# A change to a kernel

A Trainium2 kernel in raw Bass. Each change is traced through the code before it is run; then its result is given, and at the end why.

## The inputs

From the reference program:

~~~python
kernel_name = 'mk_adaln_d1_jaxref_r8_9651f8'
~~~

The reference program's inputs, by name, type and shape:

~~~text
L0_attn_x: float32 [16, 256, 128]
L0_attn_Wq: float32 [128, 128]
L0_attn_bq: float32 [128]
L0_attn_Wk: float32 [128, 128]
L0_attn_bk: float32 [128]
L0_attn_Wv: float32 [128, 128]
L0_attn_bv: float32 [128]
L0_attn_Wo: float32 [128, 128]
L0_attn_bo: float32 [128]
L0_attn_W1: float32 [128, 512]
L0_attn_b1: float32 [512]
L0_attn_W2: float32 [512, 128]
L0_attn_b2: float32 [128]
L0_attn_g1: float32 [128]
L0_attn_beta1: float32 [128]
L0_attn_g2: float32 [128]
L0_attn_beta2: float32 [128]
L0_ffn_W_r: float32 [128, 128]
L0_ffn_W_k: float32 [128, 128]
L0_ffn_W_v: float32 [128, 128]
L0_ffn_mu_r: float32 [128]
L0_ffn_mu_k: float32 [128]
L0_c: float32 [16, 128]
L0_wmod: float32 [128, 768]
~~~

## The kernel

This version passes the check below. Parts that the changes do not touch are left out, as marked.

~~~python
from contextlib import ExitStack
import numpy as np
import concourse.bass as bass
from concourse import mybir
F32 = mybir.dt.float32
ALU = mybir.AluOpType
ACT = mybir.ActivationFunctionType
S, L, D = 16, 256, 128
NC = L // 128
H, DH = 16, 8
FF = 4
EPS_ATTN = 1e-6
EPS_LN = 1e-5
WARM = 6
G1, BETA1, MU, B1, BQ, B2, G2, BETA2, BO, COLS = (S + i for i in (0, 1, 2, 4, 8, 9, 10, 11, 12, 15))
CA, CB, SAMCA, SB, MOVE, KEEP, FIRST, SHIFT, ROW, KINDS = 0, 1, 2, 3, 4, 6, 8, 10, 11, 12
G_ROW, GB_ROW, GATE_ROW = range(3)
R_W, K_W = range(2)
DIRECT = 2
BV_PARTS = ((2, 8), (8, 16))
GM_PARTS = ((0, 2), (2, 6), (6, 11), (11, 16))
X_PARTS = ((0, 1), (1, 2), (2, 4), (4, 8), (8, 16))
LAST = S - 1
def build(nc, a, out, scratch):
    with ExitStack() as ctx:
        def sb(name, shape, dt=F32):
            return ctx.enter_context(nc.sbuf_tensor(name, shape, dt))
        def sem(name):
            return ctx.enter_context(nc.semaphore(name))
        banks = [ctx.enter_context(nc.psum_tensor(f"bank{i}", [128, 512], F32)) for i in range(8)]
# ... lines 31 to 54 left out
        raw_mod = sb("raw_mod", [128, 4 * S])
        warm = sb("warm", [128, 128])
        mod_rows = sb("mod_rows", [S, 3, D])
        bv_rows = sb("bv_rows", [S, D])
# ... lines 59 to 103 left out
        NORMS = ("n1", "ny", "z", "n3", "end")
# ... lines 105 to 121 left out
        cols_mm, bv_mm, bias_mm, b1_mm = map(sem, ("cols_mm", "bv_mm", "bias_mm", "b1_mm"))
        bq_mm, bq_ok, b1_ok = map(sem, ("bq_mm", "bq_ok", "b1_ok"))
        bias_rows_ok, kb_ok = sem("bias_rows_ok"), sem("kb_ok")
        cols_ok, bv_ok = sem("cols_ok"), sem("bv_ok")
# ... lines 126 to 149 left out
        def chunked(bank):
            return bank[:, 0:NC * D].rearrange("p (c d) -> p c d", c=NC)
        def steps(step):
            for t in range(S + 1):
                step(t)
        def live(s):
            return 0 <= s < S
        def draining(t):
            return t >= S
        def part_of(parts, s):
            return next(i for i, (first, end) in enumerate(parts) if first <= s < end)
        def gate_tile(s):
            return wv_gate[s % 4]
        def attention_bank(s):
            return banks[1] if s == LAST else banks[3]
        def hidden_bank(t):
            return banks[3] if draining(t) else banks[2] if t in (2, 3) else banks[6]
        def wait_x(eng, s):
            i = part_of(X_PARTS, s)
            if s < 4 or s == X_PARTS[i][0]:
                eng.wait_ge(x_in[i], 16)
        def need(eng, signal, count, most=S):
            count = min(count, most)
            if count > 0:
                eng.wait_ge(signal, count)
# ... lines 175 to 177 left out
            def load_x(i):
                first, end = X_PARTS[i]
                sp.dma_start(x_all[:, NC * first:NC * end, :], x_dram[:, NC * first:NC * end, :]).then_inc(x_in[i], 16)
# ... lines 181 to 189 left out
            def load_bv(i):
                first, end = BV_PARTS[i]
                sp.dma_start(bv_row[:, first:end, :],
                             scratch["bv"][first:end, :].unsqueeze(0).broadcast_to([128, end - first, D])).then_inc(bv_in[i], 16)
            def load_gm(i):
                first, end = GM_PARTS[i]
                sp.dma_start(gm_rows[:, first:end, :, :],
                             scratch["rows"][first:end, :, :].unsqueeze(0).broadcast_to([128, end - first, 3, D])).then_inc(
                                 gm_in[i], 16)
# ... lines 199 to 221 left out
        def _(act):
# ... lines 223 to 230 left out
            def n1_part(s, c):
                return nc.scalar.activation(n1[s % 2][:, c, :], x_all[:, NC * s + c, :], ACT.Identity,
                                            scale=rstd_n1[s % 2][:, c:c + 1], bias=shift_n1[s % 2][:, c:c + 1])
# ... lines 234 to 248 left out
            def raw_columns(i):
                act.wait_ge(cols_mm, 2 + i)
                k = 2 - 2 * i
                nc.scalar.activation(raw_mod[:, :].rearrange("p (k s) -> p k s", k=4)[:, k:k + 2, :],
                                     banks[1][:, :].rearrange("p (k r) -> p k r", k=4)[:, k:k + 2, 0:S],
                                     ACT.Copy).then_inc(raw_ok, 1)
            def mod_col(kind, s):
                return modT[:, kind, s:s + 1]
            def attention_turned(s):
                need(act, attT_mm, s + 1)
                nc.scalar.activation(attT[:, :], banks[0][:, 0:L], ACT.Copy).then_inc(attT_ok, 1)
            def keep_first(s):
                nc.scalar.activation(keepT[:, :, 0:1], modT[:, FIRST:FIRST + 2, s:s + 1], ACT.Copy)
            def keep(i, s):
                nc.scalar.activation(keepT[:, i, 1:L], banks[2][:, 0:L - 1], ACT.Identity, scale=mod_col(KEEP + i, s),
                                     bias=mod_col(SB, s)).then_inc((keep_ok, keepk_ok)[i], 1)
            def h_turned(s):
                need(act, y_mm, s - 1)
                need(act, hT_mm, s + 1)
                nc.scalar.activation(hT[s % 2][:, :], banks[0][:, 0:L], ACT.Identity, scale=mod_col(CA, s),
                                     bias=mod_col(SHIFT, s)).then_inc(hT_ok, 1)
            def x1_turned(s):
                need(act, x1T_mm, s + 1)
                nc.scalar.activation(x1T[:, :], banks[7][:, 0:L], ACT.Identity, scale=cols[:, G1:G1 + 1],
                                     bias=beta1_b2[:, :]).then_inc(x1T_ok, 1)
            def k_exponent(s):
                if s == 0:
                    act.wait_ge(k_mm, 1)
                need(act, kb_ok, s)
                source = kb[:, :, :] if s else chunked(banks[4])
                nc.scalar.activation(exp_k[:, :, :], source, ACT.Exp, bias=neg1[:, :]).then_inc(expk_ok, 1)
            def q_exponent(s):
                need(act, q_ok, s)
                need(act, q_mm, s + 1)
                nc.scalar.activation(exp_q[:, :], banks[5][:, 0:L], ACT.Exp, bias=bq_col[:, :])
            def q_relu():
                nc.scalar.activation(relu_q[:, :], banks[5][:, 0:L], ACT.Relu, bias=bq_col[:, :]).then_inc(expq_ok, 1)
            def hidden_out(s, f):
                if f % 2 == 0:
                    need(act, (w1a_mm, w1b_mm)[f // 2], s + 1)
                bank = hidden_bank(s + 2) if f >= 2 else banks[7]
                last = nc.scalar.activation(hid[:, f, :], bank[:, f % 2 * L:(f % 2 + 1) * L], ACT.Relu, bias=b1_cols[:, f:f + 1])
                if f % 2:
                    last.then_inc((hida_ok, hidb_ok)[f // 2], 1)
            def state_out(s):
                need(act, aks_mm, s + 1)
                nc.scalar.activation(a_sb[:, :], banks[3][:, 0:D], ACT.Copy).then_inc(a_ok, 1)
            def weights_of(s):
                act.wait_ge(wvo_loaded, 16)
                need(act, wvp_ok, s - 1 - DIRECT)
                nc.scalar.activation(wv_mod[s % 2][:, :], wv, ACT.Copy, scale=mod_col(CA, s)).then_inc(wvm_ok, 1)
            def first_steps():
                act.wait_ge(hT_mm, 1)
                nc.scalar.activation(hT[0][:, :], banks[0][:, 0:L], ACT.Identity, scale=mod_col(CA, 0),
                                     bias=shift_first[:, :]).then_inc(hT_ok, 1)
                n1_part(0, 1).then_inc(n1_ok, 1)
                k_exponent(0)
                act.wait_ge(bq_ok, 1)
                q_exponent(0)
                q_relu()
                state_out(0)
                act.wait_ge(cols_ok, 5)
                h_turned(1)
                raw_columns(0)
                k_exponent(1)
                q_exponent(1)
                raw_columns(1)
                attention_turned(0)
                state_out(1)
                q_relu()
                weights_of(2)
                h_turned(2)
                act.wait_ge(gates_turned, 1)
                nc.scalar.activation(mod_rows[:, :, :], banks[2][0:S, D:4 * D].rearrange("p (k d) -> p k d", k=3),
                                     ACT.Copy).then_inc(rows_ok, 1)
                q_exponent(2)
                q_relu()
                attention_turned(1)
                x1_turned(0)
                k_exponent(2)
                act.wait_ge(b1_ok, 1)
                for f in range(FF):
                    hidden_out(0, f)
                state_out(2)
                take_n1(3)
                weights_of(3)
            def step(t):
                sa, sb_, sd, sc = t, t - 1, t - 2, t - 4
                if t < 3:
                    if t == 0:
                        first_steps()
                    return
                if live(t):
                    h_turned(sa)
                x1_turned(sd)
                if live(t - 4):
                    need(act, mix_ok, sc)
                    need(act, h2T_mm, sc + 1)
                    if sc == 0:
                        act.wait_ge(shift_cols, 2)
                    keep_first(sc)
                    keep(R_W, sc)
                    keep(K_W, sc)
                if live(t):
                    k_exponent(sa)
                    q_exponent(sa)
                    q_relu()
                if draining(t):
                    hidden_out(sd, 0)
                    attention_turned(sb_)
                else:
                    attention_turned(sb_)
                    hidden_out(sd, 0)
                for f in range(1, FF):
                    hidden_out(sd, f)
                if live(t):
                    state_out(sa)
# ... lines 366 to 387 left out
            def squared_relu(bank, relu, square, part, relu_signal, signal, count):
                nc.scalar.activation(relu[:, part], bank[:, part], ACT.Relu).then_inc(relu_signal, 1)
                act.wait_ge(relu_signal, count)
                nc.scalar.activation(square[:, part], relu[:, part], ACT.Square).then_inc(signal, 1)
# ... lines 392 to 396 left out
            def hidden_of_last(f):
                act.wait_ge((w1a_mm, w1b_mm)[f // 2], S + f % 2)
                nc.scalar.activation(hid[:, f, :], banks[(7, 3, 0, 4)[f]][:, 0:L], ACT.Relu,
                                     bias=b1_cols[:, f:f + 1]).then_inc(hid_last, 1)
            def h2_of(s, tile, signal):
                act.wait_ge(h2T_mm, s + 1)
                nc.scalar.activation(tile[:, 1:1 + L], banks[2][:, 0:L], ACT.Identity, scale=mod_col(CB, s),
                                     bias=mod_col(SB, s)).then_inc(signal, 1)
            for f in range(FF):
                hidden_of_last(f)
            act.wait_ge(mixw_ok, 5)
            h2_of(s13, h2[2], h2_13_ok)
            act.wait_ge(shift_ok, LAST - 1)
            for c in range(NC):
                last = nc.scalar.activation(n3[:, c, :], x2[s14 % 3][:, c, :], ACT.Identity, scale=rstd["n3"][:, c:c + 1],
                                            bias=shift_n3[:, c:c + 1])
            last.then_inc(n3_ok, 1)
            act.wait_ge(kk_mm, s13 + 1)
            squared_relu(banks[0], relu_k, ksqT, whole, reluk_ok, ksq_ok, s13 + 1)
            h2_of(s14, h2[0], h2_ok[0])
            act.wait_ge(r_mm, s13 + 1)
            act.wait_ge(prod_ok, s13)
            nc.scalar.activation(tanh_r[:, :, :], chunked(banks[4]), ACT.Tanh, scale=0.5).then_inc(tanh_ok, 1)
            def h2_of_last(c):
                act.wait_ge(h2T_last[c], 1)
                nc.scalar.activation(h2[1][:, 1 + c * 128:1 + (c + 1) * 128], banks[(7, 3)[c]][:, 0:128], ACT.Identity,
                                     scale=mod_col(CB, LAST), bias=mod_col(SB, LAST)).then_inc(h2_ok[1], 1)
            def squared_relu_of_last(c):
                act.wait_ge(kk_last[c], 1)
                squared_relu(banks[(0, 2)[c]], relu_last, ksq_last, (c0, c1)[c], relu_last_ok[c], ksq_last_ok[c], 1)
            def tanh_of_last(c):
                act.wait_ge(r_last[c], 1)
                nc.scalar.activation(tanh_last[:, c, :], banks[(4, 1)[c]][:, c * D:(c + 1) * D], ACT.Tanh,
                                     scale=0.5).then_inc(tanh_last_ok[c], 1)
            h2_of_last(0)
            act.wait_ge(kk_mm, s14 + 1)
            act.wait_ge(v_mm, s13 + 1)
            squared_relu(banks[0], relu_k, ksqT, whole, reluk_ok, ksq_ok, s14 + 1)
            act.wait_ge(r_mm, s14 + 1)
            act.wait_ge(prod_ok, s14)
            nc.scalar.activation(tanh_r[:, :, :], chunked(banks[4]), ACT.Tanh, scale=0.5).then_inc(tanh_ok, 1)
            h2_of_last(1)
            squared_relu_of_last(0)
            tanh_of_last(0)
            squared_relu_of_last(1)
            tanh_of_last(1)
            act.wait_ge(out_last_ok[1], 1)
            act.dma_start(out_dram[LAST, :, 1, :], out_last[:, 1, :]).then_inc(stored_last[1], 16)
        @block.gpsimd
        def _(pool):
            nc.gpsimd.memset(one_pair[:, :], 1.0).then_inc(const_pool, 1)
            nc.gpsimd.memset(ident[:, :], 0.0).then_inc(const_pool, 1)
            headmask = mask[:, 0:D].rearrange("p (h d) -> p h d", h=H)
            nc.gpsimd.memset(mask[:, 0:D], 1.0).then_inc(const_pool, 1)
            pool.wait_ge(const_pool, 3)
            nc.gpsimd.affine_select(out=ident[:, :], in_=ident[:, :], compare_op=ALU.not_equal, fill=1.0, base=0,
                                    pattern=[[-1, 128]], channel_multiplier=1).then_inc(const_pool, 1)
            nc.gpsimd.affine_select(out=headmask, in_=headmask, compare_op=ALU.is_ge, fill=0.0,
                                    base=0, pattern=[[-DH, H], [0, DH]], channel_multiplier=1).then_inc(const_pool, 1)
            pool.wait_ge(const_pool, 5)
            nc.gpsimd.affine_select(out=headmask, in_=headmask, compare_op=ALU.is_ge, fill=0.0,
                                    base=DH - 1, pattern=[[DH, H], [0, DH]], channel_multiplier=-1).then_inc(const_pool, 1)
            for p in range(2):
                nc.gpsimd.memset(wv_plus[p][:, D:D + H], 1.0 / 128).then_inc(const_pool, 1)
            pool.wait_ge(const_pool, 6)
            nc.gpsimd.tensor_copy(mask[:, D:D + H], headmask[:, :, 0]).then_inc(const_pool, 1)
            pool.wait_ge(const_dve, 4)
            def norm_scale(name, count):
                need(pool, mv_ok[name], count)
                nc.gpsimd.tensor_tensor(vare[name][:, :], mv[name][:, :, 1], eps[:, :], ALU.add).then_inc(vare_ok[name], 1)
                need(pool, vare_ok[name], count)
                dest = rstd_n1[(count - 1) % 2] if name == "n1" else rstd[name]
                if name == "n1":
                    need(pool, n1_ok, count - 2)
                if name == "n3":
                    need(pool, n3_ok, count - 1)
                nc.gpsimd.tensor_tensor(dest[:, :], vare[name][:, :], power[:, :], ALU.pow).then_inc(rstd_ok[name], 1)
            def first_scale(s):
                norm_scale("n1", s + 1)
                need(pool, rstd_ok["n1"], s + 1)
                nc.gpsimd.tensor_tensor(mean_r[:, :], mv["n1"][:, :, 0], rstd_n1[s % 2][:, :], ALU.mult).then_inc(mean_ok, 1)
                need(pool, mean_ok, s + 1)
                nc.gpsimd.tensor_tensor(shift_n1[s % 2][:, :], one_pair[:, :], mean_r[:, :], ALU.subtract).then_inc(shift_n1_ok, 1)
            def plus_row(s):
# ... lines 481 to 485 left out
                nc.gpsimd.tensor_tensor(wv_plus[s % 2][:, 0:D], wv_mod[s % 2][:, :], bv_row[:, s, :], ALU.add).then_inc(wvp_ok, 1)
            first_scale(0)
            def gate_parts():
                raw = raw_mod[:, 2 * S:4 * S].rearrange("p (k s) -> p k s", k=2)
                pool.wait_ge(raw_ok, 1)
                nc.gpsimd.tensor_scalar(gate_sign[:, :, :], raw, 0.0, 0.5, ALU.is_ge, ALU.subtract).then_inc(gate_ok, 1)
                pool.wait_ge(gate_ok, 1)
                nc.gpsimd.tensor_tensor(gate_size[:, :, :], gate_sign[:, :, :], raw, ALU.mult).then_inc(gate_ok, 1)
                pool.wait_ge(gate_ok, 2)
                nc.gpsimd.tensor_scalar(gate_pos[:, :, :], gate_size[:, :, :], 0.125, 4.0, ALU.max, ALU.mult).then_inc(gate_ok, 1)
            def gate_columns():
                pool.wait_ge(gate_ok, 3)
                nc.gpsimd.tensor_tensor(gates[:, :, :], gate_sign[:, :, :], gate_pos[:, :, :], ALU.mult).then_inc(gate_ok, 1)
                pool.wait_ge(gate_ok, 4)
                pool.wait_ge(cols_loaded, 16)
                nc.gpsimd.tensor_tensor(gate_cols[:, G_ROW:GB_ROW + 1, :], gates[:, 0:1, :].broadcast_to([128, 2, S]),
                                        cols[:, G2:G2 + 2].unsqueeze(2).broadcast_to([128, 2, S]), ALU.mult)
                nc.gpsimd.tensor_scalar(gate_cols[:, GATE_ROW, :], gates[:, 1, :], 0.5, None, ALU.mult).then_inc(gate_ok, 1)
            def gate_weights(s):
                need(pool, v_mm, s - 3)
                pool.wait_ge(gm_in[part_of(GM_PARTS, s)], 16)
                nc.gpsimd.tensor_tensor(gate_tile(s)[:, :], wvT, gm_rows[:, s, GATE_ROW, :], ALU.mult).then_inc(wvg_ok, 1)
            def x_plus_shift(s, tile):
                pool.wait_ge(gm_in[part_of(GM_PARTS, s)], 16)
                nc.gpsimd.tensor_tensor(tile[:, :, :], x_all[:, NC * s:NC * (s + 1), :],
                                        gm_rows[:, s, GB_ROW:GB_ROW + 1, :].broadcast_to([128, NC, D]),
                                        ALU.add).then_inc(xb_ok, 1)
            def take_out(s):
                need(pool, stored[s % 2], 16 * (s // 2), 16 * S)
                need(pool, prod_ok, s + 1)
                nc.gpsimd.tensor_tensor(out_sb[s % 2][:, :, :], x2[s % 3][:, :, :], prod[:, :, :], ALU.add).then_inc(out_ok, 1)
            def mixing_weights():
                pool.wait_ge(mix_loaded, 16)
                pool.wait_ge(cols_loaded, 16)
                nc.gpsimd.tensor_tensor(mix_now[:, :, :], mix_w[:, 0:2, :],
                                        cols[:, MU:MU + 2].unsqueeze(2).broadcast_to([128, 2, D]), ALU.mult).then_inc(mixw_ok, 1)
                pool.wait_ge(mixw_ok, 1)
                nc.gpsimd.tensor_tensor(mix_prev[:, :, :], mix_w[:, 0:2, :], mix_now[:, :, :],
                                        ALU.subtract).then_inc(mixw_ok, 1)
                for i in range(3):
                    nc.gpsimd.memset(h2[i][:, 0:1], 0.0).then_inc(mixw_ok, 1)
            def first_steps():
                first_scale(1)
                gate_parts()
                first_scale(2)
                gate_columns()
                norm_scale("ny", 1)
                mixing_weights()
                plus_row(2)
                first_scale(3)
                norm_scale("ny", 2)
                plus_row(3)
                x_plus_shift(0, xb)
                norm_scale("z", 1)
            def step(t):
                sa, sb_, sd, sp_, sc = t, t - 1, t - 2, t - 3, t - 4
                if t < 3:
                    if t == 0:
                        first_steps()
                    return
                if t == 3:
                    first_scale(4)
                if live(t - 4) and t < S:
                    if sc == 0:
                        pool.wait_ge(mix_loaded, 16)
                    gate_weights(sc)
                y_first = t == S
                if y_first:
                    gate_weights(LAST)
                    need(pool, x2_ok, sd)
                    x_plus_shift(sd, xb)
                    norm_scale("ny", sb_ + 1)
                if live(t - 3):
                    norm_scale("n3", sp_ + 1)
                if live(t - 1) and not y_first:
                    norm_scale("ny", sb_ + 1)
                if live(t + 2):
                    first_scale(sa + 2)
                if DIRECT <= t + 1 < S:
                    plus_row(t + 1)
                if live(t - 2) and t < S:
# ... lines 567 to 579 left out
            def tail_scale(name, part, count):
                pool.wait_ge(vare_last, count)
                nc.gpsimd.tensor_tensor(rstd[name][:, part], vare[name][:, part], power[:, part],
                                        ALU.pow).then_inc(rstd_ok[name], 1)
# ... lines 584 to 594 left out
        def _(dve):
            nc.vector.memset(warm[:, :], 1.0).then_inc(warm_ok, 1)
            nc.vector.memset(neg1[:, :], -1.0).then_inc(const_dve, 1)
            nc.vector.memset(bk_pad[:, :], 0.0).then_inc(pad_ok, 1)
# ... lines 599 to 603 left out
            def norm_stats(name, source):
                for c in range(NC):
                    ins = nc.vector.bn_stats(stats[name][:, c, :], source(c))
                ins.then_inc(stats_ok[name], 1)
            def norm_mv(name, count=None):
                if count is not None:
                    dve.wait_ge(const_dve, 1)
                    need(dve, stats_ok[name], count)
                for c in range(NC):
                    ins = nc.vector.bn_aggr(mv[name][:, c, :], stats[name][:, c, :])
                ins.then_inc(mv_ok[name], 1)
# ... lines 615 to 621 left out
            def x_chunk(t):
                return lambda c: x_all[:, NC * t + c, :]
# ... lines 624 to 631 left out
            dve.wait_ge(bq_mm, 1)
            nc.vector.tensor_tensor(bq_col[:, :], cols[:, BQ:BQ + 1], banks[7][:, 0:1], ALU.subtract).then_inc(bq_ok, 1)
            def n1_chunk(s, c):
                dve.wait_ge(shift_n1_ok, s + 1)
                return nc.vector.tensor_scalar(n1[s % 2][:, c, :], x_all[:, NC * s + c, :], rstd_n1[s % 2][:, c:c + 1],
                                               shift_n1[s % 2][:, c:c + 1], ALU.mult, ALU.add)
# ... lines 638 to 647 left out
            def direct_weights(s):
                dve.wait_ge(direct_mm, s + 1)
                dve.wait_ge(wvo_loaded, 16)
                nc.vector.scalar_tensor_tensor(wv_plus[s][:, 0:D], wv, modT[:, CA, s:s + 1], banks[2][:, s * D:(s + 1) * D],
                                               ALU.mult, ALU.add).then_inc(direct_ok, 1)
            def second_columns():
                dve.wait_ge(raw_ok, 2)
                nc.vector.tensor_scalar(modT[:, CB, :], raw_mod[:, 0:S], 1.0, None, ALU.add)
                nc.vector.tensor_copy(modT[:, SB, :], raw_mod[:, S:2 * S]).then_inc(cols_ok, 1)
# ... lines 657 to 666 left out
            def take_n3(t):
                sp_ = t - 3
                need(dve, h2T_mm, sp_)
                normalise("n3", n3, lambda c: x2[(t - 3) % 3][:, c, :], sp_ + 1, n3_ok)
            def shift_of_n3(s):
                need(dve, rstd_ok["n3"], s + 1)
                need(dve, n3_ok, min(s, LAST - 2))
                nc.vector.scalar_tensor_tensor(shift_n3[:, :], mv["n3"][:, :, 0], -1.0, rstd["n3"][:, :], ALU.mult,
                                               ALU.mult).then_inc(shift_ok, 1)
# ... lines 676 to 707 left out
            def mix_half(i, s):
                need(dve, (keep_ok, keepk_ok)[i], s + 1)
                nc.vector.scalar_tensor_tensor(mixT[:, i, :], banks[2][:, 0:L], modT[:, MOVE + i, s:s + 1],
                                               keepT[:, i, :], ALU.mult, ALU.add).then_inc((mix_ok, mixk_ok)[i], 1)
            y = chunked(banks[1])
            def u_of(s):
                return attention_bank(s)[:, 0:NC * (D + H)].rearrange("p (c e) -> p c e", c=NC)
            def q_elu(s):
                need(dve, expq_ok, s + 1)
                nc.vector.scalar_tensor_tensor(qT[:, :], exp_q[:, :], 1.0, relu_q[:, :], ALU.min, ALU.add).then_inc(q_ok, 1)
            def k_elu(s):
                need(dve, expk_ok, s + 1)
                plain = kb[:, :, :] if s else chunked(banks[4])
                nc.vector.scalar_tensor_tensor(k_sb[:, :, :], exp_k[:, :, :], 1.0, plain, ALU.min, ALU.max).then_inc(k_ok, 1)
            def k_biased(s):
                need(dve, k_mm, s + 1)
                need(dve, bias_rows_ok, 1)
                nc.vector.tensor_tensor(kb[:, :, :], chunked(banks[4]), bias_rows[:, :].unsqueeze(1).broadcast_to([128, NC, D]),
                                        ALU.add).then_inc(kb_ok, 1)
            def denominators(s):
                need(dve, u_mm, s + 1)
                nc.vector.tensor_scalar(den[:, :, :], u_of(s)[:, :, D:D + H], EPS_ATTN, None, ALU.add).then_inc(den_ok, 1)
            def reciprocals(s):
                need(dve, den_ok, s + 1)
                nc.vector.reciprocal(rden[:, :, :], den[:, :, :]).then_inc(rden_ok, 1)
            def attention(s):
                need(dve, rden_ok, s + 1)
                for c in range(NC):
                    last = nc.vector.tensor_tensor(att[:, c, :].rearrange("p (h d) -> p h d", h=H),
                                                   u_of(s)[:, c, 0:D].rearrange("p (h d) -> p h d", h=H),
                                                   rden[:, c, :].unsqueeze(2).broadcast_to([128, H, DH]), ALU.mult)
                last.then_inc(att_ok, 1)
            def masked_state(s):
                need(dve, kv_mm, s + 1)
                need(dve, u_mm, s)
                nc.vector.tensor_tensor(kvs[:, :], banks[3][:, 0:D + H], mask[:, :], ALU.mult).then_inc(kvs_ok, 1)
            def x_stats(s):
                wait_x(dve, s)
                norm_stats("n1", x_chunk(s))
            def x_mv(s):
                need(dve, mean_ok, s)
                norm_mv("n1", s + 1)
            def y_stats(s):
                need(dve, y_mm, s + 1)
                norm_stats("ny", lambda c: y[:, c, :])
            def y_norm(s):
                normalise("ny", ny, lambda c: y[:, c, :], s + 1, ny_ok)
            def first_steps():
                x_stats(1)
                x_mv(1)
                dve.wait_ge(bv_loaded, 16)
                dve.wait_ge(bv_mm, 1)
                nc.vector.scalar_tensor_tensor(bv_rows[:, :], bv_bias[:, :], 1.0 / 128, banks[6][0:S, 2 * D:3 * D], ALU.mult,
                                               ALU.add).then_inc(bv_ok, 1)
                k_elu(0)
                direct_weights(0)
                dve.wait_ge(hT_mm, 1)
                n1_chunk(1, 0)
                n1_chunk(1, 1).then_inc(n1_ok, 1)
                q_elu(0)
                dve.wait_ge(const_pool, 9)
                masked_state(0)
                x_stats(2)
                denominators(0)
                reciprocals(0)
                k_biased(1)
                attention(0)
                x_mv(2)
                k_elu(1)
                direct_weights(1)
                need(dve, aks_mm, 1)
                n1_chunk(2, 0)
                n1_chunk(2, 1).then_inc(n1_ok, 1)
                q_elu(1)
                masked_state(1)
                y_stats(0)
                norm_mv("ny", 1)
                denominators(1)
                reciprocals(1)
                attention(1)
                y_norm(0)
                k_biased(2)
                dve.wait_ge(b1_mm, 1)
                nc.vector.tensor_tensor(b1_cols[:, :], cols[:, B1:B1 + FF], banks[6][:, 0:FF], ALU.subtract).then_inc(b1_ok, 1)
                x_stats(3)
                x_mv(3)
                k_elu(2)
                q_elu(2)
                y_stats(1)
                norm_mv("ny", 2)
                second_columns()
                shift_columns()
                y_norm(1)
                masked_state(2)
                x_stats(4)
                x_mv(4)
            def step(t):
                sa, sb_, sd, sp_, sc = t, t - 1, t - 2, t - 3, t - 4
                x2_p = x2[(t - 3) % 3]
                if t < 3:
                    if t == 0:
                        first_steps()
                    return
                step_end(t - 1)
                if live(t):
                    centred(sp_)
                    denominators(sb_)
                    reciprocals(sb_)
                    k_biased(sa)
                    attention(sb_)
                    if live(t - 4):
                        mix_half(K_W, sc)
                    k_elu(sa)
                    middle(sp_)
                    need(dve, x2_ok, sp_ + 1)
                    norm_stats("n3", lambda c: x2_p[:, c, :])
                    if live(t - 4):
                        mix_half(R_W, sc)
                    norm_mv("n3", sp_ + 1)
                    y_stats(sb_)
                    q_elu(sa)
                    norm_mv("ny", sb_ + 1)
                    if live(t + 2):
                        x_stats(t + 2)
                        x_mv(t + 2)
                    masked_state(sa)
                    shift_of_n3(sp_)
                    y_norm(sb_)
                    return
                denominators(sb_)
                reciprocals(sb_)
                attention(sb_)
                mix_half(K_W, sc)
                mix_half(R_W, sc)
                centred(sp_)
                middle(sp_)
                y_stats(sb_)
                norm_mv("ny", sb_ + 1)
                need(dve, x2_ok, sp_ + 1)
                norm_stats("n3", lambda c: x2_p[:, c, :])
                norm_mv("n3", sp_ + 1)
                y_norm(sb_)
                gated(sc)
                take_n3(t)
            steps(step)
            s13, s14 = LAST - 2, LAST - 1
            def stats_of(name, source, c):
                nc.vector.bn_stats(stats[name][:, c, :], source).then_inc(stats_ok[name], 1)
            def mv_of(name, c, count):
                dve.wait_ge(stats_ok[name], count)
                nc.vector.bn_aggr(mv[name][:, c, :], stats[name][:, c, :]).then_inc(mv_ok[name], 1)
            def vare_of(name, part, count):
                dve.wait_ge(mv_ok[name], count)
                nc.vector.tensor_scalar(vare[name][:, part], mv[name][:, part, 1], EPS_LN, None, ALU.add).then_inc(vare_last, 1)
            def z_of_last(c):
                return banks[(6, 1)[c]][:, c * D:(c + 1) * D]
            def z_norm_of_last(c):
                dve.wait_ge(z_last[c], 1)
                stats_of("z", z_of_last(c), c)
                mv_of("z", c, S + c)
                vare_of("z", slice(c, c + 1), S + c)
            def centred_last(c):
                nc.vector.scalar_tensor_tensor(z1[:, c, :], z_of_last(c), mv["z"][:, c, 0:1], gm_rows[:, LAST, G_ROW, :],
                                               ALU.subtract, ALU.mult).then_inc(z1_ok, 1)
# ... lines 872 to 877 left out
            def n3_norm_of_last(c):
                dve.wait_ge(x2_last[c], 1)
                stats_of("end", x2_end[:, c, :], c)
                mv_of("end", c, 1 + c)
                vare_of("end", slice(c, c + 1), 1 + c)
            def n3_of_last(c):
                dve.wait_ge(rstd_ok["end"], 1 + c)
                nc.vector.tensor_scalar(n3_end[:, c, :], x2_end[:, c, :], mv["end"][:, c, 0:1], rstd["end"][:, c:c + 1],
                                        ALU.subtract, ALU.mult).then_inc(n3_last[c], 1)
# ... lines 887 to 892 left out
            def out_of_last(c):
                dve.wait_ge(prod_last_ok[c], 1)
                nc.vector.tensor_tensor(out_last[:, c, :], x2_end[:, c, :], prod_last[:, c, :],
                                        ALU.add).then_inc(out_last_ok[c], 1)
            z = chunked(banks[6])
            dve.wait_ge(z_mm, LAST)
            norm_stats("z", lambda c: z[:, c, :])
            norm_mv("z", LAST)
            vare_of("z", slice(0, NC), LAST)
            centred(s14)
            middle(s14)
            dve.wait_ge(x2_ok, LAST)
            norm_stats("n3", lambda c: x2[s14 % 3][:, c, :])
            norm_mv("n3", LAST)
            vare_of("n3", slice(0, NC), LAST)
            z_norm_of_last(0)
            centred_last(0)
            shift_of_n3(s14)
            z_norm_of_last(1)
            middle_last(0)
            n3_norm_of_last(0)
            centred_last(1)
            middle_last(1)
            n3_of_last(0)
            n3_norm_of_last(1)
            gated(s13)
            n3_of_last(1)
            gated(s14)
            gated_last(0)
            out_of_last(0)
            gated_last(1)
            out_of_last(1)
        @block.tensor
        def _(pe):
            pe.wait_ge(warm_ok, 1)
            def keep_warm(count):
                for _ in range(count):
                    nc.tensor.matmul(banks[7][:, 0:128], warm[:, :], warm[:, :], start=True, stop=True)
            keep_warm(WARM)
            def modulation_columns(bank, chunks, first=0):
                for i, chunk in enumerate(chunks, first):
                    last = nc.tensor.matmul(bank[:, i * 128:(i + 1) * 128], wmod[:, chunk * D:(chunk + 1) * D],
                                            siluT[:, :].unsqueeze(1).broadcast_to([128, 128 // S, S]), start=True, stop=True)
                return last
            pe.wait_ge(kq_loaded, 16)
            pe.wait_ge(cols_loaded, 16)
            nc.tensor.matmul(banks[7][:, 0:D], wq, cols[:, BO:BO + 1].broadcast_to([128, 128]), start=True,
                             stop=True).then_inc(bq_mm, 1)
            nc.tensor.matmul(banks[6][:, D:2 * D], cols[:, BO:BO + 1].broadcast_to([128, 128]), wk, start=True, stop=False)
            pe.wait_ge(const_dve, 5)
            pe.wait_ge(bias_loaded, 16)
            nc.tensor.matmul(banks[6][:, D:2 * D], neg_row[:, :], bk_pad[:, :], start=False, stop=True).then_inc(bias_mm, 1)
            pe.wait_ge(silu_ok, 2)
            pe.wait_ge(wmod_loaded[0], 16)
            modulation_columns(banks[1], (1, 0)).then_inc(cols_mm, 1)
            def second_modulation(chunks, first):
                pe.wait_ge(wmod_loaded[1], 16)
                pe.wait_ge(cols_ok, 4)
                modulation_columns(banks[1], chunks, first).then_inc(cols_mm, 1)
            def turn_gates():
                pe.wait_ge(gate_ok, 5)
                pe.wait_ge(direct_ok, DIRECT)
                for i in range(3):
                    last = nc.tensor.transpose(banks[2][0:S, (1 + i) * D:(2 + i) * D], gate_cols[:, i, :], ident[:, :])
                last.then_inc(gates_turned, 1)
            def hidden_bias(f0, f1):
                for f in range(f0, f1):
                    last = nc.tensor.matmul(banks[6][:, f:f + 1], w1[:, f * 128:(f + 1) * 128], cols[:, B2:B2 + 1],
                                            start=True, stop=True)
                if f1 == FF:
                    last.then_inc(b1_mm, 1)
            def bv_product():
                pe.wait_ge(cols_ok, 4)
                pe.wait_ge(wvo_loaded, 16)
                nc.tensor.matmul(banks[6][0:S, 2 * D:3 * D], modT[:, ROW, :], wv, start=True, stop=True).then_inc(bv_mm, 1)
            def direct_row(s):
                pe.wait_ge(bv_ok, 1)
                nc.tensor.matmul(banks[2][:, s * D:(s + 1) * D], ident[0:S, s:s + 1].broadcast_to([S, 128]), bv_rows[:, :],
                                 start=True, stop=True).then_inc(direct_mm, 1)
            def transpose_in(bank, tile, signal):
                for c in range(NC):
                    last = nc.tensor.transpose(bank[:, c * 128:(c + 1) * 128], tile[:, c, :], ident[:, :])
                last.then_inc(signal, 1)
            def residual_into(bank, tileT, c):
                return nc.tensor.matmul(bank[:, c * D:(c + 1) * D], tileT[:, c * 128:(c + 1) * 128], ident[:, :],
                                        start=(c == 0), stop=False, is_transpose=True)
            def feed_forward_out(f0, f1):
                for f in range(f0, f1):
# ... lines 981 to 1004 left out
            def attention_product(s):
                if live(s):
# ... lines 1007 to 1010 left out
                    for c in range(NC):
                        last = nc.tensor.matmul(attention_bank(s)[:, c * (D + H):(c + 1) * (D + H)],
                                                qT[:, c * 128:(c + 1) * 128], kvs[:, :], start=True, stop=True)
                    last.then_inc(u_mm, 1)
            def mix_products(t):
                sc = t - 4
                if live(t - 4):
# ... lines 1018 to 1020 left out
                    need(pe, mixk_ok, sc + 1)
                    nc.tensor.matmul(banks[0][:, 0:L], wkT, mixT[:, 1, :], start=True, stop=True).then_inc(kk_mm, 1)
                    need(pe, mix_ok, sc + 1)
                    need(pe, kb_ok, sc + 4, LAST)
                    for c in range(NC):
                        last = nc.tensor.matmul(banks[4][:, c * D:(c + 1) * D], mixT[:, 0, c * 128:(c + 1) * 128], wrT,
                                                start=True, stop=True)
                    last.then_inc(r_mm, 1)
            def k_product(s):
                if s == 0:
                    pe.wait_ge(bias_rows_ok, 1)
                    nc.tensor.matmul(chunked(banks[4]), ident[:, :], bias_rows[:, :].unsqueeze(1).broadcast_to([128, NC, D]),
                                     start=True, stop=False)
                    bv_product()
                elif s == 1:
                    pe.wait_ge(k_ok, 1)
                need(pe, hT_ok, s + 1)
                need(pe, kb_ok, s - 1)
                need(pe, tanh_ok, s - 4)
                for c in range(NC):
                    last = nc.tensor.matmul(banks[4][:, c * D:(c + 1) * D], hT[s % 2][:, c * 128:(c + 1) * 128],
                                            wk, start=(s > 0 and c == 0), stop=(c == NC - 1))
                last.then_inc(k_mm, 1)
            def q_product(s):
                need(pe, q_ok, s)
                need(pe, prod_ok, s - 4)
                nc.tensor.matmul(banks[5][:, 0:L], wq, hT[s % 2][:, :], start=True, stop=True).then_inc(q_mm, 1)
            def state_product(s):
                need(pe, k_ok, s + 1)
                need(pe, kvs_ok, s)
                need(pe, att_ok, s)
                for c in range(NC):
                    last = nc.tensor.matmul(banks[3][:, 0:D], n1[s % 2][:, c, :], k_sb[:, c, :], start=(c == 0),
                                            stop=(c == NC - 1))
                last.then_inc(aks_mm, 1)
            def value_of_state(s):
                need(pe, a_ok, s + 1)
                if s < DIRECT:
                    pe.wait_ge(direct_ok, s + 1)
                else:
                    need(pe, wvp_ok, s - 1)
                nc.tensor.matmul(banks[3][:, 0:D + H], a_sb[:, :], wv_plus[s % 2][:, :], start=True, stop=True).then_inc(kv_mm, 1)
            def n1_transposes(s):
                need(pe, n1_ok, s + 1)
                need(pe, attT_ok, s - 1)
                need(pe, reluk_ok, s - 4)
                transpose_in(banks[0], n1[s % 2], hT_mm)
            def ny_transposes(s):
                need(pe, ny_ok, s + 1)
                need(pe, hida_ok, s)
                transpose_in(banks[7], ny, x1T_mm)
            def hidden_product(s, f):
                bank = hidden_bank(s + 2) if f >= 2 else banks[7]
                return nc.tensor.matmul(bank[:, f % 2 * L:(f % 2 + 1) * L], w1[:, f * 128:(f + 1) * 128], x1T[:, :],
                                        start=True, stop=True)
            def first_steps():
                pe.wait_ge(const_pool, 4)
                pe.wait_ge(n1_turn, 1)
                transpose_in(banks[0], n1[1], hT_mm)
                k_product(0)
                q_product(0)
                direct_row(0)
                state_product(0)
                pe.wait_ge(direct_ok, 1)
                direct_row(1)
                value_of_state(0)
                n1_transposes(1)
                second_modulation((2, 5), 2)
                attention_product(0)
                k_product(1)
                q_product(1)
                pe.wait_ge(raw_ok, 1)
                second_modulation((4, 3), 0)
                attention_transposes(0)
                state_product(1)
                output_product(0)
                value_of_state(1)
                n1_transposes(2)
                turn_gates()
                attention_product(1)
                k_product(2)
                q_product(2)
                pe.wait_ge(w12_loaded, 16)
                pe.wait_ge(bv_ok, 1)
                hidden_bias(0, 2)
                attention_transposes(1)
                hidden_bias(2, FF)
                ny_transposes(0)
                output_product(1)
                need(pe, x1T_ok, 1)
                hidden_product(0, 0)
                hidden_product(0, 1).then_inc(w1a_mm, 1)
                pe.wait_ge(rows_ok, 1)
                hidden_product(0, 2)
                hidden_product(0, 3).then_inc(w1b_mm, 1)
                state_product(2)
                pe.wait_ge(b1_ok, 1)
                for c in range(NC):
                    residual_into(banks[6], x1T, c)
                need(pe, hida_ok, 1)
                feed_forward_out(0, 2)
                value_of_state(2)
                need(pe, hidb_ok, 1)
                feed_forward_out(2, 3)
                n1_transposes(3)
                feed_forward_out(3, FF).then_inc(z_mm, 1)
# ... lines 1127 to 1188 left out
            def value_of_mix(s):
# ... lines 1190 to 1193 left out
                for c in range(NC):
                    last = nc.tensor.matmul(banks[5][:, c * D:(c + 1) * D], ksqT[:, c * 128:(c + 1) * 128], gate_tile(s)[:, :],
                                            start=True, stop=True)
                last.then_inc(v_mm, 1)
            steps(step)
            s13, s14 = LAST - 2, LAST - 1
            def tokens(c):
                return slice(c * 128, (c + 1) * 128)
            def hidden_of_last(f):
                return nc.tensor.matmul(banks[(7, 3, 0, 4)[f]][:, 0:L], w1[:, f * 128:(f + 1) * 128], x1T[:, :],
                                        start=True, stop=True)
            pe.wait_ge(x1T_ok, S)
            hidden_of_last(0).then_inc(w1a_mm, 1)
# ... lines 1207 to 1214 left out
            for c in range(NC):
                dest = banks[(6, 1)[c]][:, c * D:(c + 1) * D]
                nc.tensor.matmul(dest, x1T[:, tokens(c)], ident[:, :], start=True, stop=False, is_transpose=True)
                for f in range(FF):
                    if c == 0:
# ... lines 1220 to 1222 left out
            def value_product(s):
                pe.wait_ge(ksq_ok, s + 1)
                pe.wait_ge(wvg_ok, s + 1)
                pe.wait_ge(prod_ok, s)
                for c in range(NC):
                    last = nc.tensor.matmul(banks[5][:, c * D:(c + 1) * D], ksqT[:, tokens(c)], gate_tile(s)[:, :],
                                            start=True, stop=True)
                last.then_inc(v_mm, 1)
            def key_product(bank, tile, first, count):
                nc.tensor.matmul(bank[:, first:first + count], mix_now[:, K_W, :], tile[:, 1 + first:1 + first + count],
                                 start=True, stop=False)
                return nc.tensor.matmul(bank[:, first:first + count], mix_prev[:, K_W, :], tile[:, first:first + count],
                                        start=False, stop=True)
            def receptance_product(bank, tile, c):
                nc.tensor.matmul(bank[:, c * D:(c + 1) * D], tile[:, 1 + c * 128:1 + (c + 1) * 128], mix_now[:, R_W, :],
                                 start=True, stop=False)
                return nc.tensor.matmul(bank[:, c * D:(c + 1) * D], tile[:, tokens(c)], mix_prev[:, R_W, :], start=False,
                                        stop=True)
            def transpose_last(c):
                pe.wait_ge(n3_last[c], 1)
                pe.wait_ge(hid_last, FF)
                nc.tensor.transpose(banks[(7, 3)[c]][:, 0:128], n3_end[:, c, :], ident[:, :]).then_inc(h2T_last[c], 1)
            def key_last(c):
                pe.wait_ge(h2_ok[1], c + 1)
                if c == 0:
                    pe.wait_ge(reluk_ok, LAST)
                else:
                    pe.wait_ge(h2_ok[0], 1)
                key_product(banks[(0, 2)[c]], h2[1], c * 128, 128).then_inc(kk_last[c], 1)
            def receptance_last(c):
                if c == 0:
                    pe.wait_ge(tanh_ok, LAST)
                else:
                    pe.wait_ge(z1_ok, S + 1)
                receptance_product(banks[(4, 1)[c]], h2[1], c).then_inc(r_last[c], 1)
            def value_last(c):
                pe.wait_ge(ksq_last_ok[c], 1)
                pe.wait_ge(wvg_ok, S)
                if c == 0:
                    pe.wait_ge(prod_ok, LAST)
                nc.tensor.matmul(banks[(5, 6)[c]][:, c * D:(c + 1) * D], ksq_last[:, tokens(c)], gate_tile(LAST)[:, :],
                                 start=True, stop=True).then_inc(v_last[c], 1)
            pe.wait_ge(h2_13_ok, 1)
            pe.wait_ge(mixw_ok, 5)
            pe.wait_ge(reluk_ok, s13)
            key_product(banks[0], h2[2], 0, L).then_inc(kk_mm, 1)
            pe.wait_ge(tanh_ok, s13)
            for c in range(NC):
                last = receptance_product(banks[4], h2[2], c)
            last.then_inc(r_mm, 1)
            pe.wait_ge(n3_ok, LAST)
            transpose_in(banks[2], n3, h2T_mm)
            value_product(s13)
            pe.wait_ge(h2_ok[0], 1)
            pe.wait_ge(reluk_ok, s13 + 1)
            key_product(banks[0], h2[0], 0, L).then_inc(kk_mm, 1)
            transpose_last(0)
            pe.wait_ge(tanh_ok, s13 + 1)
            for c in range(NC):
                last = receptance_product(banks[4], h2[0], c)
            last.then_inc(r_mm, 1)
            transpose_last(1)
            key_last(0)
            value_product(s14)
            receptance_last(0)
            key_last(1)
            value_last(0)
            receptance_last(1)
            value_last(1)
def kernel(**inputs):
    import concourse.bacc as bacc
    from concourse.bass_utils import run_bass_kernel_spmd
    nc = bacc.Bacc("TRN2", target_bir_lowering=False, num_devices=1)
    attn = {n: inputs[f"L0_attn_{n}"] for n in ("x", "Wq", "bq", "Wk", "bk", "Wv", "bv", "Wo", "bo", "W1", "b1", "W2", "b2",
                                               "g1", "beta1", "g2", "beta2")}
    ffn = {n: inputs[f"L0_ffn_{n}"] for n in ("W_r", "W_k", "W_v", "mu_r", "mu_k")}
    laid_out = {
        "x": attn["x"],
        "wmod": inputs["L0_wmod"],
        "cols": np.concatenate([np.asarray(inputs["L0_c"]).T]
                               + [np.reshape(v, (-1, 128)).T for v in (
                                   attn["g1"], attn["beta1"], ffn["mu_r"], ffn["mu_k"], attn["b1"], attn["bq"],
                                   attn["b2"], attn["g2"], attn["beta2"], attn["bo"], attn["bo"], attn["bo"])], axis=1),
        "kqvo": np.stack([attn[n] for n in ("Wk", "Wq", "Wv", "Wo")], axis=1),
        "w12": np.stack([attn["W1"], np.reshape(attn["W2"], (FF, 128, D)).transpose(1, 0, 2).reshape(128, FF * D)], axis=1),
        "mix_w": np.stack([np.asarray(ffn[n]).T for n in ("W_r", "W_k", "W_v")], axis=1),
        "bk": attn["bk"],
        "bv": attn["bv"],
    }
    arrays, aps = {}, {}
    for name, arr in laid_out.items():
        arr = np.ascontiguousarray(arr)
        arrays[f"in_{name}"] = arr
        aps[name] = nc.dram_tensor(f"in_{name}", arr.shape, mybir.dt.from_np(arr.dtype), kind="ExternalInput").ap()
    out = nc.dram_tensor("out", (S, L, D), F32, kind="ExternalOutput").ap()
    scratch = {"bv": nc.dram_tensor("bv_rows_dram", (S, D), F32, kind="Internal").ap(),
               "rows": nc.dram_tensor("mod_rows_dram", (S, 3, D), F32, kind="Internal").ap()}
    build(nc, aps, out, scratch)
    r = run_bass_kernel_spmd(nc, [arrays], core_ids=[0])
    return r.results[0]["out"]
~~~

## The check

Each version is built for the chip and then run in the instruction-level simulator with its race detector on. The run must end, and the outputs must be finite and agree with the reference within bounds. A version can fail by a data race, a semaphore race, a deadlock, NaN or inf, wrong values, a read of memory that it has not written, or a refusal by the build. The simulator fills memory that was never written with NaN and refuses most reads of bytes that still belong to an earlier tile. The race detector takes semaphore waits and drains, with what follows from them, as order. Queue order serves between TensorE's matmuls and transposes, except in the row-tile case below; on another engine it does not order a compute instruction's write after an earlier compute instruction's read, whatever the distance. It also counts as data races, when nothing orders them, two engines on one PSUM bank and 32-partition quadrant, reads included; two matmuls from different row tiles of one tiling mode into one bank and quadrant; and two Pool instructions in which different Q7 cores both read or both write the same 16 partitions, the cores being counted from each operand's start partition. A wait on an engine's compute instruction covers its earlier compute instructions. Most reads of SBUF or PSUM bytes last written under another tensor's name are refused, padding included.

## Change 1, to the kernel above

~~~diff
--- before.py
+++ after.py
@@ -314,18 +314,18 @@
                 q_exponent(1)
                 raw_columns(1)
                 attention_turned(0)
+                q_relu()
                 state_out(1)
-                q_relu()
                 weights_of(2)
                 h_turned(2)
                 act.wait_ge(gates_turned, 1)
                 nc.scalar.activation(mod_rows[:, :, :], banks[2][0:S, D:4 * D].rearrange("p (k d) -> p k d", k=3),
                                      ACT.Copy).then_inc(rows_ok, 1)
                 q_exponent(2)
-                q_relu()
                 attention_turned(1)
                 x1_turned(0)
                 k_exponent(2)
+                q_relu()
                 act.wait_ge(b1_ok, 1)
                 for f in range(FF):
                     hidden_out(0, f)
@@ -432,13 +432,13 @@
             act.wait_ge(kk_mm, s14 + 1)
             act.wait_ge(v_mm, s13 + 1)
             squared_relu(banks[0], relu_k, ksqT, whole, reluk_ok, ksq_ok, s14 + 1)
+            h2_of_last(1)
             act.wait_ge(r_mm, s14 + 1)
             act.wait_ge(prod_ok, s14)
             nc.scalar.activation(tanh_r[:, :, :], chunked(banks[4]), ACT.Tanh, scale=0.5).then_inc(tanh_ok, 1)
-            h2_of_last(1)
             squared_relu_of_last(0)
+            squared_relu_of_last(1)
             tanh_of_last(0)
-            squared_relu_of_last(1)
             tanh_of_last(1)
             act.wait_ge(out_last_ok[1], 1)
             act.dma_start(out_dram[LAST, :, 1, :], out_last[:, 1, :]).then_inc(stored_last[1], 16)
@@ -526,8 +526,8 @@
                     nc.gpsimd.memset(h2[i][:, 0:1], 0.0).then_inc(mixw_ok, 1)
             def first_steps():
                 first_scale(1)
+                first_scale(2)
                 gate_parts()
-                first_scale(2)
                 gate_columns()
                 norm_scale("ny", 1)
                 mixing_weights()
@@ -765,14 +765,14 @@
                 n1_chunk(1, 0)
                 n1_chunk(1, 1).then_inc(n1_ok, 1)
                 q_elu(0)
+                x_stats(2)
                 dve.wait_ge(const_pool, 9)
                 masked_state(0)
-                x_stats(2)
+                x_mv(2)
                 denominators(0)
                 reciprocals(0)
                 k_biased(1)
                 attention(0)
-                x_mv(2)
                 k_elu(1)
                 direct_weights(1)
                 need(dve, aks_mm, 1)
@@ -827,11 +827,14 @@
                     y_stats(sb_)
                     q_elu(sa)
                     norm_mv("ny", sb_ + 1)
+                    if t == 3:
+                        shift_of_n3(sp_)
                     if live(t + 2):
                         x_stats(t + 2)
                         x_mv(t + 2)
                     masked_state(sa)
-                    shift_of_n3(sp_)
+                    if t > 3:
+                        shift_of_n3(sp_)
                     y_norm(sb_)
                     return
                 denominators(sb_)
@@ -927,7 +930,7 @@
             pe.wait_ge(warm_ok, 1)
             def keep_warm(count):
                 for _ in range(count):
-                    nc.tensor.matmul(banks[7][:, 0:128], warm[:, :], warm[:, :], start=True, stop=True)
+                    nc.tensor.matmul(banks[7][:, 128:256], warm[:, :], warm[:, :], start=True, stop=True)
             keep_warm(WARM)
             def modulation_columns(bank, chunks, first=0):
                 for i, chunk in enumerate(chunks, first):
@@ -1074,12 +1077,14 @@
                 return nc.tensor.matmul(bank[:, f % 2 * L:(f % 2 + 1) * L], w1[:, f * 128:(f + 1) * 128], x1T[:, :],
                                         start=True, stop=True)
             def first_steps():
+                keep_warm(1)
                 pe.wait_ge(const_pool, 4)
                 pe.wait_ge(n1_turn, 1)
                 transpose_in(banks[0], n1[1], hT_mm)
                 k_product(0)
                 q_product(0)
                 direct_row(0)
+                keep_warm(1)
                 state_product(0)
                 pe.wait_ge(direct_ok, 1)
                 direct_row(1)
@@ -1284,8 +1289,8 @@
             transpose_last(1)
             key_last(0)
             value_product(s14)
+            key_last(1)
             receptance_last(0)
-            key_last(1)
             value_last(0)
             receptance_last(1)
             value_last(1)
~~~

### Trace

1. Hunks in order.
 - ACT first_steps: `q_relu()` of step 1 goes before `state_out(1)`, that of step 2 after `k_exponent(2)`; relu_q, bank 5, expq_ok.
 - ACT tail: `h2_of_last(1)` goes before the tanh of s14, and `squared_relu_of_last(1)` before `tanh_of_last(0)`.
 - Pool: `first_scale(2)` goes before `gate_parts()`.
 - DVE first_steps: `x_stats(2)` goes before `masked_state(0)`, and `x_mv(2)` right after it.
 - DVE step: `shift_of_n3` is earlier at t == 3.
 - PE: keep_warm writes bank 7 columns 128:256; two calls are added in first_steps.
 - PE tail: `key_last(1)` goes before `receptance_last(0)`.

2. q_relu. In step 1, `q_exponent(1)` already waited q_ok 1 and q_mm 2, so relu_q is free and bank 5 is full. In step 2, does the delay form a cycle? `attention_turned(1)` needs attention of 1, `x1_turned(0)` needs ny of 0, and `k_exponent(2)` needs kb_ok 2. DVE issues attention(1), y_norm(0) and k_biased(2) before q_elu(2), so expq_ok 3 is not demanded by any of them. Bank 5 is not rewritten until q_product(3), which waits q_ok 3. Closed.

3. ACT and PE tails. h2T_last[1] comes from `transpose_last(1)`, behind tanh_ok 14 and n3_last[1]. DVE issues n3_of_last(1) before gated(s14), so tanh_ok 15 is not in that printed path. `key_last(1)` needs h2_ok[1] at 2 and h2_ok[0] at 1; both now precede tanh 15 on ACT. It writes bank 2, whose previous reader h2_of(s14) is covered by h2_ok[0]. `receptance_last(0)` keeps its tanh_ok 15 wait for bank 4. kk_last[1] is produced before r_last[0], matching ACT's new order. The bodies of gated and gated_last are left out; nothing printed closes a cycle.

4. Pool first_scale(2), count = 3. It overwrites rstd_n1[0] and shift_n1[0], behind `need(pool, n1_ok, count - 2)`, value 1. n1_ok is raised by ACT's `n1_part(0, 1)` and by DVE's `n1_chunk(1, 1)`. Can DVE's increment stand in for ACT's, now that the raw_ok wait comes later? The preceding wait is mv_ok 3, raised by x_mv(2), after masked_state(0). That waited kv_mm 1, so PE waited a_ok 1, which ACT raises in state_out(0) after n1_part(0, 1). Both increments are therefore ordered before the Pool's wait. `x_mv(2)` placed after `masked_state(0)` closes it.

5. DVE x_stats(2) overwrites the n1 stats that x_mv(1) read. n1_chunk(1, 0) waited shift_n1_ok 2, behind mv_ok 2, so those reads are complete. x_mv(2) waits mean_ok 2, which first_scale(1) raises before anything depends on first_scale(2). No cycle there.

6. shift_of_n3(0) at t == 3 needs rstd_ok["n3"] 1. Pool runs first_scale(4), then norm_scale("n3", 1), both before first_scale(5); the mv it needs was issued earlier by DVE. Its n3_ok wait has count 0. This closes.

7. keep_warm columns. The initial six writes lie before the bq matmul on the same engine, and warm is filled behind warm_ok 1. `start=True` clears bits in the whole bank, but the bq product is a single finished matmul, so its data stays.

8. The second added call follows direct_row(0), which waits bv_ok 1. DVE raises bv_ok in first_steps, after `nc.vector.tensor_tensor(bq_col[:, :], ..., banks[7][:, 0:1], ALU.subtract)`. That read is complete, and ACT's first bank 7 read comes much later. Closed.

9. The first added call stands ahead of `pe.wait_ge(const_pool, 4)` and `pe.wait_ge(n1_turn, 1)`. Is the bq_col read ordered before it? PE's printed waits after the bq matmul are const_dve 5, bias_loaded, silu_ok 2 and wmod_loaded[0]. None is bq_ok. The constants feed work ahead of the column products, silu feeds the column products themselves, and no printed increment of them follows the bq_col read. DVE waits only bq_mm 1, which is before the new matmul. So PE may write bank 7, partitions 0-127, while DVE reads column 0 of the same bank and quadrants. Disjoint columns do not help: the Trainium skill's PSUM page puts collisions at bank × 32-partition quadrant.

10. Caveat: PE's step and the silu_ok increments lie in left-out lines, so a hidden order cannot be excluded. On the printed lines the order is absent.

11. Weighing: all the reorders close. The fault met first is the keep_warm(1) heading PE's first_steps against DVE's read of bank 7 for bq_col. The forecast is a data race by PSUM bank conflict.

Verdict before the run: it fails with a data race (chance of passing: 17 in 100).

### Result

The version failed with a data race.

~~~text
PsumBankConflict: PSUM bank conflict (core 0): DVE READ(bank7) and the earlier PE WRITE(bank7) both use PSUM bank 7, partitions 0-31, and nothing orders them: the earlier instruction is PE instruction #12 and engine DVE is only synchronized with PE instructions through #7.
Prior Instruction I-2578 :  PE Matmult out=[dt.float32@bank7_set+128:[[512, 128], [1, 128]]] in=[dt.float32@warm_set:[[128, 128], [1, 128]], dt.float32@warm_set:[[128, 128], [1, 128]]] start_tensor_calc=True stop_tensor_calc=True tile_size=(128, 128) tile_position=(0, 0) 
Current Instruction I-1411 : DVE TensorTensor wait:S[bq_mm]>=1 out=[dt.float32@bq_col_set:[[1, 128], [1, 1]]] in=[dt.float32@cols_set+24:[[31, 128], [1, 1]], dt.float32@bank7_set:[[512, 128], [1, 1]]] op=AluOpType.subtract  update:S[bq_ok]++1
~~~

## Trying a fix

Step 9 found it. PE instruction #12 is the added `keep_warm(1)` after six warm matmuls, the bq product #7, two bias and two modulation matmuls; DVE's `bq_mm` wait reaches only #7. The write needs `bq_ok` 1; step 8's second call is already covered.

~~~diff
--- before.py
+++ after.py
@@ -1078,4 +1078,5 @@
                                         start=True, stop=True)
             def first_steps():
+                pe.wait_ge(bq_ok, 1)
                 keep_warm(1)
                 pe.wait_ge(const_pool, 4)
~~~

`bq_ok` is raised by the DVE subtract that reads bank 7, so waiting for 1 orders the added matmul after that read. `bq_mm` was issued earlier on PE, so the printed lines form no cycle. The left-out DVE lines before the subtract could hold a wait on later PE work, though that is unlikely. A second fault in the reordered tails, partly left out, is the larger risk; the printed reorders close. Chance of passing: 82 in 100.

The patched version passed the check.

The run confirms that waiting for `bq_ok` closes the reported race, that it adds no deadlock and that no second fault hid behind it; the patched version was not run on a chip. The patch cures the fault and keeps the whole change. It gives up the overlap of the added matmul with DVE's subtract. Whether the PE work behind it could overlap the subtract before depends on the `n1_turn` increment, which is left out. Moving the call behind `direct_row(0)`, which waits `bv_ok`, would need no new wait.

## Why change 1 failed

The deciding rule is in the check's text and on the Trainium skill's PSUM page: two engines may not use one bank and 32-partition quadrant at once, whatever the columns. Before the change, the next PE write to that bank after the `wq` product was `ny_transposes(0)`, whose `ny_ok` wait follows DVE's read.

A chip could be harmed when the two accesses overlap in time: the skill page reports a `PSUM_COLLISION` error and wrong data for colliding readers. Whether they overlap on a chip was not run.

The trace in hindsight. The trace's forecast was right. Step 9 decided it: "None is bq_ok", with the bank-and-quadrant rule setting aside the disjoint columns. Step 10 left open a hidden order, since the `silu_ok` and some `const_dve` increments are left out; the message settles it with "nothing orders them". Step 8's clearing of the second added call holds. Steps 3 and 6 rest partly on left-out bodies (`gated`, `gated_last`, `step_end`); the patched version keeps those reorders, so the simulator accepts them, which settles nothing about a chip.

To carry over. When a filler matmul is added on a PSUM bank, look for every other engine's read or write of that bank and quadrant, and for an order between it and the matmul. For an earlier access, a wait ahead of the matmul on the access itself or on a later compute instruction of its engine, directly or through a chain of waits, gives that order; a later access must likewise be ordered after the matmul. Different columns do not separate them.
